# Start-up weight folding: new order of the fold and copy-out steps on the tensor, scalar and vector engines

A Trainium2 kernel in raw Bass, reviewed for correctness before it was run.

## The reference

~~~python
import numpy as np
import jax
import jax.numpy as jnp
def _softmax(x, axis=-1):
    return jax.nn.softmax(x, axis=axis)
def _gelu(x):
    return jax.nn.gelu(x, approximate=True)
def _silu(x):
    return jax.nn.silu(x)
def _sigmoid(x):
    return jax.nn.sigmoid(x)
def _layernorm(x, axis=-1, eps=1e-05):
    m = jnp.mean(x, axis=axis, keepdims=True)
    v = jnp.var(x, axis=axis, keepdims=True)
    return (x - m) / jnp.sqrt(v + eps)
def _scatter_add(tgt, idx, src, axis=0):
    return tgt.at[idx].add(src)
def _segment_sum(src, seg, n):
    return jax.ops.segment_sum(src, seg, n)
kernel_name = 'mk_xattn_ffn_d1_seqx_r8_f4d3d4'
def setup_inputs(seed: int=0):
    np.random.seed(seed)
    _w = jnp.asarray
    def _rec_inputs():
        import jax
        import jax.numpy as jnp
        _rk = jax.random.key(seed)
        x = -0.0002928 + 1 * jax.random.normal(jax.random.fold_in(_rk, 1), (64, 64, 256), jnp.float32)
        _lenS = 64 - jax.random.randint(jax.random.fold_in(_rk, 7), (64,), 0, max(1, 64 // 4) + 1, jnp.int32)
        _lenS2 = 64 - jax.random.randint(jax.random.fold_in(_rk, 8), (64,), 0, max(1, 64 // 4) + 1, jnp.int32)
        _ctx_512P = jax.random.normal(jax.random.fold_in(_rk, 11), (64, 16, 64), jnp.float32)
        _ctx_512c = jax.random.dirichlet(jax.random.fold_in(_rk, 511), 0.3 * jnp.ones((16,), jnp.float32), (64, 64))
        _ctx_512t = jnp.einsum('bsk,bkd->bsd', _ctx_512c, _ctx_512P)
        _ctx_512t = _ctx_512t * jax.lax.rsqrt(jnp.mean(jnp.square(_ctx_512t)) + 1e-12) * 0.953939
        ctx_512 = 0.000227908 + 0.99994 * (_ctx_512t + 0.3 * jax.random.normal(jax.random.fold_in(_rk, 611), (64, 64, 64), jnp.float32))
        return (x, ctx_512)
    x, ctx_512 = _rec_inputs()
    def _L0_xattn_setup():
        import jax, jax.numpy as jnp
        import numpy as np
        B, S, L = (2, 128, 128)
        DIM_Q, H, K, D_C, D_CQ, R = (256, 16, 128, 64, 192, 64)
        def _rope_tables(seq_len, dim, dtype):
            inv_freq = 1.0 / 10000.0 ** (jnp.arange(0, dim, 2, dtype=dtype) / dim)
            t = jnp.arange(seq_len, dtype=dtype)
            freqs = t[:, None] * inv_freq[None, :]
            sin = jnp.repeat(jnp.sin(freqs), 2, axis=-1)
            cos = jnp.repeat(jnp.cos(freqs), 2, axis=-1)
            return (sin, cos)
        def _rotate_half(x):
            h = x.shape[-1] // 2
            return jnp.concatenate([-x[..., h:], x[..., :h]], axis=-1)
        key = jax.random.key(seed)
        ks = jax.random.split(key, 8)
        s_in = 1.0 / np.sqrt(DIM_Q)
        s_k = 1.0 / np.sqrt(K)
        s_cq = 1.0 / np.sqrt(D_CQ)
        s_c = 1.0 / np.sqrt(D_C)
        return {'hidden_q': jax.random.normal(ks[0], (B, S, DIM_Q), jnp.float32), 'kv_c': jax.random.normal(ks[1], (B, L, D_C), jnp.float32), 'Wq': jax.random.normal(ks[2], (H * K, DIM_Q), jnp.float32) * s_in, 'w_kc_q': jax.random.normal(ks[3], (H, K, D_CQ), jnp.float32) * s_k, 'w_kc_kv': jax.random.normal(ks[4], (H, K, D_C), jnp.float32) * s_k, 'W_qr': jax.random.normal(ks[5], (H, D_CQ, R), jnp.float32) * s_cq / np.sqrt(R), 'W_kr': jax.random.normal(ks[6], (H, D_C, R), jnp.float32) * s_c, 'Wo': jax.random.normal(ks[7], (DIM_Q, H * K), jnp.float32) * s_k}
    _L0_xattn_all = _L0_xattn_setup()
    _L0_xattn_in = {k: v for k, v in _L0_xattn_all.items() if k in ('Wq', 'w_kc_q', 'w_kc_kv', 'W_qr', 'W_kr', 'Wo')}
    del _L0_xattn_all
    def _L0_ffn_setup():
        import jax, jax.numpy as jnp
        import numpy as np
        EPS_NORM = 1e-12
        EPS_Q = 1e-05
        def simple_rmsnorm(x):
            d = x.shape[-1]
            n = jnp.maximum(jnp.linalg.norm(x, axis=-1, keepdims=True), EPS_NORM)
            return x / n * jnp.sqrt(jnp.asarray(d, x.dtype))
        def activation_quant(x):
            scale = 127.0 / jnp.clip(jnp.max(jnp.abs(x), axis=-1, keepdims=True), EPS_Q, None)
            return jnp.clip(jnp.round(x * scale), -128.0, 127.0) / scale
        def weight_quant(w):
            scale = 1.0 / jnp.clip(jnp.mean(jnp.abs(w)), EPS_Q, None)
            return jnp.clip(jnp.round(w * scale), -1.0, 1.0) / scale
        def bitlinear158(x, w):
            xn = simple_rmsnorm(x)
            xq = xn + jax.lax.stop_gradient(activation_quant(xn) - xn)
            wq = w + jax.lax.stop_gradient(weight_quant(w) - w)
            return jnp.einsum('bsd,od->bso', xq, wq)
        key = jax.random.key(seed)
        k1, k2, k3 = jax.random.split(key, 3)
        dim, inner = (256, 1024)
        x = jax.random.normal(k1, (4, 256, dim), dtype=jnp.float32)
        w1 = jax.random.normal(k2, (inner, dim), dtype=jnp.float32) * 0.02
        w2 = jax.random.normal(k3, (dim, inner), dtype=jnp.float32) * 0.02
        return {'x': x, 'w1': w1, 'w2': w2}
    _L0_ffn_all = _L0_ffn_setup()
    _L0_ffn_in = {k: v for k, v in _L0_ffn_all.items() if k in ('w1', 'w2')}
    del _L0_ffn_all
    return {'x': x, 'ctx_512': ctx_512, 'L0_xattn_Wq': _L0_xattn_in['Wq'], 'L0_xattn_w_kc_q': _L0_xattn_in['w_kc_q'], 'L0_xattn_w_kc_kv': _L0_xattn_in['w_kc_kv'], 'L0_xattn_W_qr': _L0_xattn_in['W_qr'], 'L0_xattn_W_kr': _L0_xattn_in['W_kr'], 'L0_xattn_Wo': _L0_xattn_in['Wo'], 'L0_ffn_w1': _L0_ffn_in['w1'], 'L0_ffn_w2': _L0_ffn_in['w2']}
def reference(x, ctx_512, L0_xattn_Wq, L0_xattn_w_kc_q, L0_xattn_w_kc_kv, L0_xattn_W_qr, L0_xattn_W_kr, L0_xattn_Wo, L0_ffn_w1, L0_ffn_w2):
    import jax
    import jax.numpy as jnp
    def _L0_xattn_ref(hidden_q, kv_c, Wq, w_kc_q, w_kc_kv, W_qr, W_kr, Wo):
        import jax, jax.numpy as jnp
        import numpy as np
        B, S, L = (2, 128, 128)
        DIM_Q, H, K, D_C, D_CQ, R = (256, 16, 128, 64, 192, 64)
        def _rope_tables(seq_len, dim, dtype):
            inv_freq = 1.0 / 10000.0 ** (jnp.arange(0, dim, 2, dtype=dtype) / dim)
            t = jnp.arange(seq_len, dtype=dtype)
            freqs = t[:, None] * inv_freq[None, :]
            sin = jnp.repeat(jnp.sin(freqs), 2, axis=-1)
            cos = jnp.repeat(jnp.cos(freqs), 2, axis=-1)
            return (sin, cos)
        def _rotate_half(x):
            h = x.shape[-1] // 2
            return jnp.concatenate([-x[..., h:], x[..., :h]], axis=-1)
        b, s, _ = hidden_q.shape
        l = kv_c.shape[1]
        q_hk = (hidden_q @ Wq.T).reshape(b, s, H, K)
        q_big = jnp.einsum('bshk,hkq->bshq', q_hk, w_kc_q)
        sin, cos = _rope_tables(l, D_C, kv_c.dtype)
        kv_rope = kv_c * cos[None] + _rotate_half(kv_c) * sin[None]
        q_r = jnp.einsum('bshq,hqr->bhsr', q_big, W_qr)
        k_r = jnp.einsum('bld,hdr->bhlr', kv_rope, W_kr)
        scores = jnp.einsum('bhsr,bhlr->bhsl', q_r, k_r)
        attn = jax.nn.softmax(scores, axis=-1)
        ctx_c = jnp.einsum('bhsl,bld->bhsd', attn, kv_rope)
        ctx_lat = jnp.einsum('bhsd,hkd->bshk', ctx_c, w_kc_kv)
        out = ctx_lat.reshape(b, s, H * K) @ Wo.T
        return out
    def _L0_ffn_ref(x, w1, w2):
        import jax, jax.numpy as jnp
        import numpy as np
        EPS_NORM = 1e-12
        EPS_Q = 1e-05
        def simple_rmsnorm(x):
            d = x.shape[-1]
            n = jnp.maximum(jnp.linalg.norm(x, axis=-1, keepdims=True), EPS_NORM)
            return x / n * jnp.sqrt(jnp.asarray(d, x.dtype))
        def activation_quant(x):
            scale = 127.0 / jnp.clip(jnp.max(jnp.abs(x), axis=-1, keepdims=True), EPS_Q, None)
            return jnp.clip(jnp.round(x * scale), -128.0, 127.0) / scale
        def weight_quant(w):
            scale = 1.0 / jnp.clip(jnp.mean(jnp.abs(w)), EPS_Q, None)
            return jnp.clip(jnp.round(w * scale), -1.0, 1.0) / scale
        def bitlinear158(x, w):
            xn = simple_rmsnorm(x)
            xq = xn + jax.lax.stop_gradient(activation_quant(xn) - xn)
            wq = w + jax.lax.stop_gradient(weight_quant(w) - w)
            return jnp.einsum('bsd,od->bso', xq, wq)
        h = bitlinear158(x, w1)
        h = jax.nn.gelu(h, approximate=False)
        return bitlinear158(h, w2)
    x = x + _L0_xattn_ref(_layernorm(x, axis=-1), ctx_512, L0_xattn_Wq, L0_xattn_w_kc_q, L0_xattn_w_kc_kv, L0_xattn_W_qr, L0_xattn_W_kr, L0_xattn_Wo)
    x = x + _L0_ffn_ref(_layernorm(x, axis=-1), L0_ffn_w1, L0_ffn_w2)
    return x
_drawn_inputs = setup_inputs
def setup_inputs(seed=0):
    import zlib
    import numpy as np
    out = dict(_drawn_inputs(seed))
    spreads = {}
    factors = {}
    for name, (base, spread) in spreads.items():
        noise = np.random.default_rng([zlib.crc32(name.encode()), seed]).standard_normal(out[name].shape)
        drawn = base * np.exp(spread * noise) if base else spread * noise
        out[name] = jnp.asarray(drawn.astype(out[name].dtype))
    for name, factor in factors.items():
        out[name] = (out[name] * factor).astype(out[name].dtype)
    return out
~~~

## The kernel before

This version passed the check below.

Parts that the change does not touch are left out, as marked.

~~~python
from contextlib import ExitStack
import numpy as np
import concourse.bass as bass
from concourse import mybir
F32 = mybir.dt.float32
F32R = mybir.dt.float32r
BF16 = mybir.dt.bfloat16
I32 = mybir.dt.int32
ALU = mybir.AluOpType
ACT = mybir.ActivationFunctionType
AX = mybir.AxisListType
P = 128
B, S, D = 64, 64, 256
L, DC = 64, 64
H, K = 16, 128
DCQ, R = 192, 64
F = 1024
HP = H // 2
KC = D // P
FC = F // P
NT = B * S // P
BB = 4
NB = B // BB
TB = BB * S
SLOTS = HP * 2
MAGIC = 1.5 * 2.0 ** 23
EPS_LN = 1e-5
EPS_Q = 1e-5
EPS_N = 1e-12
GT = 4
NG = NT // GT
GR = 4
GB = 4
RSTD_STEPS = 4
PART = 8
WARM = 16
SHARED = 24
KR = 8
YR = 4
LAST = NT + 10
def norm_count(j):
    return sum(6 if 2 <= i < NB else 4 for i in range(j + 1))
def build(nc, x, kv, wq, wk_t, wqr, wkr_t, wkv, wo_t, w1_t, w2_t, consts, out):
    with ExitStack() as ctx:
# ... lines 45 to 134 left out
        ps = [ctx.enter_context(nc.psum_tensor(f"ps{i}", [P, 512], F32)) for i in range(4)]
        hps = [ctx.enter_context(nc.psum_tensor(f"hps{i}", [P, 1024], F32)) for i in range(2)]
        bank = [ps[0][:, :], ps[1][:, :], ps[2][:, :], ps[3][:, :],
                hps[0][:, 0:512], hps[0][:, 512:1024], hps[1][:, 0:512], hps[1][:, 512:1024]]
        QB, CB, SB, T, O = bank[0:2], bank[2:4], bank[4:6], bank[6], bank[7]
        rinv_d = nc.dram_tensor("rinv_d", [2, 2, 2, 512], F32, kind="Internal").ap()
# ... lines 141 to 151 left out
        sem = {n: ctx.enter_context(nc.semaphore(n)) for n in names}
# ... lines 153 to 166 left out
        STATS = (8, 10, 12, 15, 18, 21, 24, 26, 28, 30, 32)
# ... lines 168 to 196 left out
        FOLD = [CB[0], CB[1], O, O]
        USES = [("k", 0), ("e",), ("x", 0), ("a", 0), ("a", 1), ("q", 0, 0), ("q", 0, 1), ("x", 1), ("q", 0, 2), ("q", 0, 3)]
# ... lines 199 to 234 left out
        FB, DB, AT = bank[2:4], bank[4:6], [bank[6], bank[7], bank[2], bank[3]]
# ... lines 236 to 261 left out
        with nc.Block() as block:
# ... lines 263 to 448 left out
                    if n == 4 or n % 2 and 7 <= n < 16:
                        reciprocal_deviations(pool, n // 2)
                    if n % 2 == 0 and tile(n + 4):
                        norm_x(pool, n + 4)
                        norm_x(pool, n + 5)
                    if n % 2 == 0 and 0 <= n - 9 < SHARED:
                        g_round(n - 9)
                    if n == 2:
                        ternary_1()
                    if n in (3, 4):
                        round_2(0, n - 3)
                        round_2(1, n - 3)
            @block.scalar
            def _(act):
                def q_out(k, b):
                    act.wait_ge(sem["queries"], 4 * k + b + 1)
                    at_least(act, sem["scores"], 2 * (k - 1))
                    act.activation(qf[:, k % 2, 2 * b:2 * b + 2, :], turn_bank("q", k, b).rearrange("p (h t) -> p h t", t=TB), ACT.Copy).then_inc(sem["q_copied"], 1)
                def kvt_out(m):
                    act.wait_ge(sem["kvt_turned"], m + 1)
                    at_least(act, sem["scores"], 4 * m - 3)
                    act.activation(kvt[:, 4 * m % KR:4 * m % KR + 4, :], turn_bank("k", m).rearrange("p (i c) -> p i c", c=P), ACT.Copy).then_inc(sem["kvt_copied"], 1)
                def exp(u, b):
                    act.wait_ge(sem["shifted"], 2 * u + b + 1)
                    at_least(act, sem["contexts"], u - 1)
                    at_least(act, sem["quad_sums"], 2 * u + b - 3)
                    act.activation(pe32[:, u % 2, b, :], SB[b], ACT.Exp).then_inc(sem["exp_done"], 1)
                def ctx_hi(u, b):
                    act.wait_ge(sem["ctx_divided"], 2 * u + b + 1)
                    at_least(act, sem["projected"], u - 1)
                    act.activation(ch[:, u % 2, :, b * S:(b + 1) * S], cr[:, :, b * S:(b + 1) * S], ACT.Copy).then_inc(sem["ctx_hi"], 1)
                def square_x(t):
                    act.wait_ge(sem["x_centred"], t + 1)
                    at_least(act, sem["x_squared"], t)
                    at_least(act, sem["g_squared"], t - 4)
                    act.activation(sqj[:, 0:D], yc[:, t % YR, :], ACT.Square, scale=float(D) ** -0.5, accum_out=hscale(stat, t)).then_inc(sem["x_squared"], 1)
                def gelu(t, half):
                    act.wait_ge(sem["hidden"], 2 * t + half + 1)
                    if half == 0:
                        act.wait_ge(sem["norm_steps"], norm_count(t // 2))
                        at_least(act, sem[f"g_rounded{t % 2}"], (t - GB) // 2 + 1)
                        at_least(act, sem["g_maxima"], t - GB + 1)
                        at_least(act, sem["g_squared"], t - GB + 1)
                    act.activation(g[:, t % GB, 512 * half:512 * half + 512], turn_bank("h", t, half), ACT.Gelu, scale=hscale(scl, t)).then_inc(sem["gelu_done"], 1)
                def square_g(t):
                    act.wait_ge(sem["gelu_done"], 2 * t + 2)
                    at_least(act, sem["g_squared"], t)
                    act.wait_ge(sem["x_squared"], min(t + 5, NT))
                    act.activation(sqj[:, :], g[:, t % GB, :], ACT.Square, scale=float(F) ** -0.5, accum_out=gscale(stat, t)).then_inc(sem["g_squared"], 1)
                def w_sum(k, part):
                    w = (w1_s[:, part // 2, 512 * (part % 2):512 * (part % 2) + 512], w2_s[:, 2 * part:2 * part + 2, :].rearrange("p a n -> p (a n)"))[k]
                    if part == 0:
                        act.wait_ge(sem[("w1_loaded", "w2_loaded")[k]], 16)
                    at_least(act, sem["w_abs_sums"], 4 * k + part)
                    act.activation(wabs_s[:, :], w, ACT.Abs, accum_out=wabs[:, k, part:part + 1]).then_inc(sem["w_abs_sums"], 1)
                def b_hi(q):
                    act.wait_ge(sem["b_made"], q + 1)
                    act.activation(bh[:, 2 * q:2 * q + 2, :], FOLD[q].rearrange("p (h d) -> p h d", d=D), ACT.Copy).then_inc(sem["b_hi_done"], 1)
                def t_out(hh):
                    act.wait_ge(sem["t_made"], hh + 1)
                    act.activation(t_s[:, 4 * hh:4 * hh + 4, :], FB[hh].rearrange("p (j k) -> p j k", k=K), ACT.Copy).then_inc(sem["t_copied"], 1)
                def d_out(hh):
                    act.wait_ge(sem["d_made"], 2 * hh + 1)
                    act.activation(d_s[:, 0, 4 * hh:4 * hh + 4, :], DB[0][:, 256 * hh:256 * hh + 256].rearrange("p (j d) -> p j d", d=DC),
                                   ACT.Copy).then_inc(sem["d_act"], 1)
                def at_out(hh):
                    act.wait_ge(sem["at_made"], 2 * hh + 1)
                    act.activation(at_s[:, 4 * hh:4 * hh + 2, :], AT[2 * hh].rearrange("p (j d) -> p j d", d=D), ACT.Copy).then_inc(sem["at_act"], 1)
                def a_hi(q):
                    act.wait_ge(sem["a_made"], q + 1)
                    act.activation(ah[:, q % 2, (q // 2) * 512:(q // 2 + 1) * 512], turned_a(q), ACT.Copy).then_inc(sem["a_hi"], 1)
                def output_weights():
                    act.wait_ge(sem["d_made"], 4)
                    act.dma_start(wkv_s[:, :, :], wkv).then_inc(sem["wkv_loaded"], 16)
                    act.wait_ge(sem["at_made"], 4)
                    act.dma_start(wo_s[:, :, :], wo_t).then_inc(sem["wo_loaded"], 16)
                last_factors(act, 0)
                for e in (1, 0):
                    act.dma_start(wkr_s[R * e:R * e + R, :, :], wkr_t).then_inc(sem["kr_loaded"], 16)
                act.wait_ge(sem["const_set"], 1)
                act.activation(warm[:, NB:NB + 1], ones[:, 0:1], ACT.Exp)
                t_out(0)
                d_out(0)
                kvt_out(0)
                t_out(1)
                at_out(0)
                x_hi(act, 0)
                d_out(1)
                a_hi(0)
                a_hi(1)
                at_out(1)
                output_weights()
                q_out(0, 0)
                a_hi(2)
                a_hi(3)
                q_out(0, 1)
                x_hi(act, 1)
                w_sum(0, 0)
                q_out(0, 2)
                w_sum(0, 1)
                q_out(0, 3)
                w_sum(0, 2)
                w_sum(0, 3)
                for n in range(LAST):
                    k, b = n // 2 + 1, 2 * (n % 2)
                    if n % 2 == 0 and tile(n - 7):
                        gelu(n - 7, 0)
                        gelu(n - 7, 1)
                        if tile(n):
                            act.activation(warm[:, n // 2:n // 2 + 1], ones[:, 0:1], ACT.Exp)
                    if k < NB:
                        q_out(k, b)
                    if n % 2 and k + 1 < NB:
                        x_hi(act, k + 1)
                    if tile(n - 4):
                        square_x(n - 4)
                    if n % 2 and tile(n - 8):
                        square_g(n - 8)
                    if tile(n - 2):
                        ctx_hi(n - 2, 0)
                        ctx_hi(n - 2, 1)
                    if k < NB:
                        q_out(k, b + 1)
                    if tile(n):
                        exp(n, 0)
                        exp(n, 1)
                    if n % 2 == 0 and tile(n - 8):
                        square_g(n - 8)
                    if turns(n):
                        kvt_out((n + 2) // 4)
                    if n == 0:
                        b_hi(0)
                    if n < 3:
                        b_hi(n + 1)
                    if n == 1:
                        for part in range(4):
                            w_sum(1, part)
                    if n % 2 and tile(n - 7):
                        gelu(n - 7, 0)
                        gelu(n - 7, 1)
            @block.tensor
            def _(pe):
                def kv_t(m):
                    free_bank(pe, "k", m)
                    at_least(pe, sem["rope_done"], min((4 * m + 4) // PART, 3))
                    for i in range(4):
                        ins = pe.transpose(turn_bank("k", m)[:, i * P:(i + 1) * P], kvn[:, 4 * m + i:4 * m + i + 2, :].rearrange("p j d -> p (j d)"), ident[:, :])
                    ins.then_inc(sem["kvt_turned"], 1)
                def queries(k, b):
                    if b == 0:
                        pe.wait_ge(sem["xt_lo"], k + 1)
                    if k == 0 and b % 2 == 0:
                        pe.wait_ge(sem["a_lo_done"], b + 2)
                    free_bank(pe, "q", k, b)
                    for j in range(2):
                        o = turn_bank("q", k, b)[:, j * TB:(j + 1) * TB]
                        cols = slice((2 * b + j) * P, (2 * b + j + 1) * P)
                        for c in range(KC):
                            pe.matmul(o, ah[:, c, cols], xh[:, k % 2, c, :], start=(c == 0), stop=False)
                            pe.matmul(o, ah[:, c, cols], xl[:, k % 2, c, :], start=False, stop=False)
                            m = pe.matmul(o, al[:, c, cols], xh[:, k % 2, c, :], start=False, stop=(c == KC - 1))
                    m.then_inc(sem["queries"], 1)
                def scores(u):
                    k = u // 2
                    if u % 2 == 0:
                        pe.wait_ge(sem["q_copied"], 4 * k + 4)
                    pe.wait_ge(sem["kvt_copied"], u // 4 + 1)
                    if u == 0:
                        pe.wait_ge(sem["end_copied"], 1)
                    at_least(pe, sem["exp_done"], 2 * u)
                    for b in range(2):
                        cols = slice((u % 2) * P + b * S, (u % 2) * P + (b + 1) * S)
                        for gg in range(2):
# ... lines 622 to 671 left out
                    if q == 3:
                        pe.wait_ge(sem["b_lo_done"], 3)
                    for j in range(2):
                        for gg in range(2):
                            h = 2 * (2 * q + j) + gg
                            m = pe.matmul(FOLD[q][gg * DC:(gg + 1) * DC, j * D:(j + 1) * D], wkv_s[:, h, :], wo_s[:, h, :], start=True, stop=True,
                                          skip_group_check=True)
                    m.then_inc(sem["b_made"], 1)
                def up(t, half):
                    pe.wait_ge(sem[f"xqt_turned{t % 2}"], 16 * (t // 2 + 1))
                    if t == 0 and half == 0:
                        pe.wait_ge(sem["w_ternary"], 2)
                    free_bank(pe, "h", t, half)
                    for c in range(KC):
                        m = pe.matmul(turn_bank("h", t, half), xqt[:, t % 2, c, :], w1q[:, c, 512 * half:512 * half + 512], start=(c == 0), stop=(c == KC - 1))
                    m.then_inc(sem["hidden"], 1)
                def down(t):
                    pe.wait_ge(sem[f"gqt_turned{t % 2}"], 16 * (t // 2 + 1))
                    pe.wait_ge(sem["residuals"], min(t + 8, NT))
                    if t == 0:
                        pe.wait_ge(sem["w_ternary"], 4)
                    at_least(pe, sem["outputs"], t)
                    for c in range(FC):
                        m = pe.matmul(O[:, D:2 * D], qt[:, t % 2, c, :], w2q[:, c, :], start=(c == 0), stop=(c == FC - 1))
                    m.then_inc(sem["products"], 1)
                def idle(out, times):
                    for i in range(times):
                        pe.matmul(out[:, 0:P], ones[:, :], ones[:, :], start=True, stop=True)
                def first_fold(hh):
                    pe.wait_ge(sem[f"qr_k_loaded{hh}"], 64)
                    for j in range(4):
                        for first in (True, False):
                            for e in range(2):
                                i, h = 2 * j + e, 8 * hh + 2 * j + e
                                rows = slice(R * hh, R * hh + R)
                                w, v = (wqr_a[:, h, :], wk_a[:, h, :]) if first else (wqr_b[rows, i, :], wk_b[rows, i, :])
                                m = pe.matmul(FB[hh][R * e:R * e + R, j * K:(j + 1) * K], w, v, start=first, stop=not first,
                                              skip_group_check=True)
                    m.then_inc(sem["t_made"], 1)
                def second_fold(hh):
                    if hh == 0:
                        pe.wait_ge(sem["kr_loaded"], 32)
                    pe.wait_ge(sem["t_copied"], hh + 1)
                    for j in range(4):
                        for e in range(2):
                            half, o = slice(R * e, R * e + R), 256 * hh + j * DC
                            m = pe.matmul(DB[e][:, o:o + DC], t_s[half, 4 * hh + j, :], wkr_s[half, 8 * hh + 2 * j + e, :],
                                          start=True, stop=True, skip_group_check=True)
                            if j == 3:
                                m.then_inc(sem["d_made"], 1)
                def third_fold(hh):
                    pe.wait_ge(sem[f"wq_loaded{hh}"], 16)
                    pe.wait_ge(sem["d_act"], hh + 1)
                    pe.wait_ge(sem["d_dve"], hh + 1)
                    for j in range(4 * hh, 4 * hh + 4):
                        for e in range(2):
                            m = pe.matmul(AT[j // 2][DC * e:DC * e + DC, (j % 2) * D:(j % 2 + 1) * D], d_s[:, e, j, :], wq_s[:, 2 * j + e, :],
                                          start=True, stop=True, skip_group_check=True)
                        if j % 2:
                            m.then_inc(sem["at_made"], 1)
                def turn_a(q):
                    if q < 2:
                        free_bank(pe, "a", q)
                    if q % 2 == 0:
                        pe.wait_ge(sem["at_act"], q // 2 + 1)
                        pe.wait_ge(sem["at_dve"], q // 2 + 1)
                    for j in range(4):
                        m = pe.transpose(turned_a(q)[:, j * P:(j + 1) * P], at_s[:, 4 * (q // 2) + j, (q % 2) * P:(q % 2 + 1) * P], ident[:, :])
                    m.then_inc(sem["a_made"], 1)
                def end_t():
                    free_bank(pe, "e")
                    pe.wait_ge(sem["const_set"], 2)
                    pe.transpose(turn_bank("e")[:, 0:P], kvn[:, NT - 1:NT + 1, :].rearrange("p j d -> p (j d)"), ident[:, :]).then_inc(sem["end_made"], 1)
                pe.wait_ge(sem["const_set"], 1)
                idle(O, WARM)
                first_fold(0)
                idle(O, 3)
                second_fold(0)
                idle(O, 3)
                pe.wait_ge(sem["ident_loaded"], 16)
                pe.wait_ge(sem["first_turned"], 2)
                kv_t(0)
                end_t()
                idle(O, 2)
                first_fold(1)
                third_fold(0)
                x_t(pe, 0)
                second_fold(1)
                turn_a(0)
                turn_a(1)
                third_fold(1)
                queries(0, 0)
                turn_a(2)
                turn_a(3)
                queries(0, 1)
                x_t(pe, 1)
                queries(0, 2)
                queries(0, 3)
                for n in range(LAST):
                    k, b = n // 2 + 1, 2 * (n % 2)
                    if tile(n):
                        scores(n)
                    if n % 2 == 0 and tile(n - 7):
                        up(n - 7, 0)
                        up(n - 7, 1)
                        if tile(n - 3):
                            project(n - 3, 0)
                        if n <= NT:
                            turned(n)
                    if k < NB:
                        queries(k, b)
                    if n % 2 and k + 1 < NB:
                        x_t(pe, k + 1)
                    if (n % 2 or not tile(n - 7)) and n <= NT:
                        turned(n)
                    if n == 3:
                        pe.wait_ge(sem["b_lo_done"], HP // 2)
                    if tile(n - 3):
                        if n % 2 or not tile(n - 7):
                            project(n - 3, 0)
                        project(n - 3, 1)
                    if 0 < n < 3:
                        fold_out(n + 1)
                    if k < NB:
                        queries(k, b + 1)
                    if n % 2 and tile(n - 7):
                        up(n - 7, 0)
                    if n == 0:
                        idle(CB[0], 8)
                    if n in (0, 2):
                        w_total(n // 2)
                    if tile(n):
                        shifts(n)
                    if n == 0:
                        pe.wait_ge(sem["wkv_loaded"], 16)
                        pe.wait_ge(sem["wo_loaded"], 16)
                        fold_out(0)
                        fold_out(1)
                    if turns(n):
                        kv_t((n + 2) // 4)
                    if tile(n - 1):
                        if n == 1:
                            pe.wait_ge(sem["b_lo_done"], 2)
                        contexts(n - 1)
                    if tile(n - 10):
                        down(n - 10)
                    if n % 2 and tile(n - 7):
                        up(n - 7, 1)
            @block.vector
            def _(dve):
                def quadrant_max(u, b):
                    if b == 0:
                        dve.wait_ge(sem["scores"], u + 1)
                        if u == 0:
                            dve.wait_ge(sem["const_set"], 4)
                    dve.tensor_reduce(red[:, u % 2, 16 * b:16 * b + 16], SB[b].rearrange("p (k s) -> p k s", s=32), AX.X, ALU.max,
                                      apply_transpose=True).then_inc(sem["quad_maxima"], 1)
                def quadrant_sum(u, b):
                    dve.wait_ge(sem["exp_done"], 2 * u + b + 1)
                    if b == 0:
                        at_least(dve, sem["red_turned"], u)
                    dve.tensor_reduce(red[:, (u + 1) % 2, 64 + 16 * b:80 + 16 * b], pe32[:, u % 2, b, :].rearrange("p (k s) -> p k s", s=32),
                                      AX.X, ALU.add, apply_transpose=True).then_inc(sem["quad_sums"], 1)
                def row_max(u):
                    dve.wait_ge(sem["red_turned"], u + 1)
                    at_least(dve, sem[f"shift_rows{u % 2}"], 32 * (u // 2))
                    dve.tensor_reduce(nmax[:, u % 2, :].rearrange("p (g s) -> p g s", s=32),
                                      T[0:32, 0:P].rearrange("p (g a s) -> p g s a", g=2, a=2), AX.X, ALU.max, negate=True).then_inc(sem["row_maxima"], 1)
                def row_sum(u):
                    hi = slice(64, 96)
                    dve.wait_ge(sem["red_turned"], u + 2)
                    dve.tensor_reduce(rs[hi, u % 2, :].rearrange("p (g s) -> p g s", s=32),
                                      T[hi, 0:P].rearrange("p (g a s) -> p g s a", g=2, a=2), AX.X, ALU.add).then_inc(sem["rinv_steps"], 1)
# ... lines 845 to 849 left out
                        dve.wait_ge(sem["contexts"], u + 1)
                        dve.wait_ge(sem["rinv_spread"], 32 * (u + 1))
                        at_least(dve, sem["ctx_lo"], 2 * u)
                    dve.tensor_tensor(cr[:, :, b * S:(b + 1) * S], CB[b].rearrange("p (h s) -> p h s", s=S),
                                      rb[:, b, :].rearrange("p (h s) -> p h s", s=S), ALU.mult).then_inc(sem["ctx_divided"], 1)
                def residual(t):
                    dve.wait_ge(sem["projected"], t + 1)
                    dve.scalar_tensor_tensor(out=xs[:, t, :], in0=O[:, 0:D], scalar=1.0, in1=xs[:, t, :], op0=ALU.mult, op1=ALU.add,
                                             accum_out=xsum[:, t:t + 1]).then_inc(sem["residuals"], 1)
                def x_max(t):
                    dve.wait_ge(sem["x_centred"], t + 1)
                    dve.tensor_reduce(hscale(amax, t), yc[:, t % YR, :], AX.X, ALU.max, apply_absolute_value=True).then_inc(sem["x_maxima"], 1)
                def x_scale(p):
                    c = slice(2 * p, 2 * p + 2)
                    dve.wait_ge(sem["x_maxima"], 2 * p + 2)
                    dve.scalar_tensor_tensor(out=gm[:, c], in0=amax[:, p, 0:2], scalar=FLOOR1, in1=level[:, 0:2], op0=ALU.max, op1=ALU.mult).then_inc(sem["x_scale_steps"], 1)
                    dve.wait_ge(sem["x_scale_steps"], 2 * p + 1)
                    dve.reciprocal(c1[:, c], gm[:, c]).then_inc(sem["x_scale_steps"], 1)
                def g_max(t):
                    dve.wait_ge(sem["gelu_done"], 2 * t + 2)
                    dve.tensor_reduce(gscale(amax, t), g[:, t % GB, :], AX.X, ALU.max, apply_absolute_value=True).then_inc(sem["g_maxima"], 1)
                def g_scale(t):
                    c = slice(t, t + 1)
                    dve.wait_ge(sem["g_maxima"], t + 1)
                    dve.scalar_tensor_tensor(out=gm[:, c], in0=gscale(amax, t), scalar=FLOOR2, in1=level[:, 2:3], op0=ALU.max, op1=ALU.mult).then_inc(sem["g_scale_steps"], 1)
                    dve.wait_ge(sem["g_scale_steps"], 2 * t + 1)
                    dve.reciprocal(c2[:, c], gm[:, c]).then_inc(sem["g_scale_steps"], 1)
                def g_round(t):
                    gt = g[:, t % GB, :]
                    dve.wait_ge(sem["g_scale_steps"], 2 * (t + 1))
                    dve.wait_ge(sem["g_squared"], t + 1)
                    dve.tensor_scalar(gt, gt, c2[:, t:t + 1], MAGIC, ALU.mult, ALU.add).then_inc(sem["g_raised"], 1)
                    dve.wait_ge(sem["g_raised"], (t - SHARED) // 2 + 1)
                    dve.wait_ge(sem["g_rounded1"], t // 2)
                    dve.wait_ge(sem["gqt_turned1"], 16 * (t // 2))
                    dve.tensor_scalar(qb[:, 1, :], gt, 1.0, -MAGIC, ALU.mult, ALU.add).then_inc(sem["g_rounded1"], 1)
                def finish(t):
                    dve.wait_ge(sem["products"], t + 1)
                    dve.wait_ge(sem["norm_steps"], norm_count(t // 2 + 2))
                    at_least(dve, sem[f"out_stored{t % 2}"], 16 * (t // 2))
                    dve.scalar_tensor_tensor(out=yo[:, t % 2, :], in0=O[:, D:2 * D], scalar=gscale(scl, t),
                                             in1=xs[:, t, :], op0=ALU.mult, op1=ALU.add).then_inc(sem["outputs"], 1)
                def w_means(k):
                    c = slice(k, k + 1)
                    dve.wait_ge(sem["w_totals"], k + 1)
                    dve.tensor_reduce(wtotal[:, c], T[:, 2 * P + 4 * k:2 * P + 4 * k + 4], AX.X, ALU.add).then_inc(sem["w_mean_steps"], 1)
                    dve.wait_ge(sem["w_mean_steps"], 4 * k + 1)
                    dve.tensor_scalar(wmean[:, c], wtotal[:, c], 1.0 / (F * D), EPS_Q, ALU.mult, ALU.max).then_inc(sem["w_mean_steps"], 1)
                    dve.tensor_scalar(wfactor[:, 2 * k:2 * k + 2], wtotal[:, c].to_broadcast([P, 2]), 1.0 / (F * D * 127.0), EPS_Q / 127.0,
                                      ALU.mult, ALU.max).then_inc(sem["w_mean_steps"], 1)
                    dve.wait_ge(sem["w_mean_steps"], 4 * k + 2)
                    dve.reciprocal(wscale[:, c], wmean[:, c]).then_inc(sem["w_mean_steps"], 1)
                    dve.wait_ge(sem["w_mean_steps"], 4 * k + 4)
                def ternary(n):
                    if n == 0:
                        dve.tensor_scalar(w1_s[:, :, :], w1_s[:, :, :], wscale[:, 0:1], 1.0, ALU.mult, ALU.min).then_inc(sem["w_rounded"], 1)
                    else:
                        dve.wait_ge(sem["w_rounded"], 1)
                        dve.tensor_scalar(w1_s[:, :, :], w1_s[:, :, :], -1.0, MAGIC, ALU.max, ALU.add).then_inc(sem["w_rounded"], 1)
                def clip_2(c):
                    dve.wait_ge(sem["w2_rounded"], c + 3)
                    dve.tensor_scalar(w2q[:, 4 * c:4 * c + 4, :], w2_s[:, 4 * c:4 * c + 4, :], 1.0, -1.0, ALU.min, ALU.max).then_inc(sem["w_ternary"], 1)
                def b_lo(q):
                    dve.wait_ge(sem["b_hi_done"], q + 1)
                    dve.tensor_tensor(bl[:, 2 * q:2 * q + 2, :].rearrange("p h d -> p (h d)"), FOLD[q],
                                      bh[:, 2 * q:2 * q + 2, :].bitcast(F32).rearrange("p h d -> p (h d)"), ALU.subtract).then_inc(sem["b_lo_done"], 1)
                def d_out(hh):
                    dve.wait_ge(sem["d_made"], 2 * hh + 2)
                    dve.tensor_copy(d_s[:, 1, 4 * hh:4 * hh + 4, :], DB[1][:, 256 * hh:256 * hh + 256].rearrange("p (j d) -> p j d", d=DC)).then_inc(sem["d_dve"], 1)
                def at_out(hh):
                    dve.wait_ge(sem["at_made"], 2 * hh + 2)
                    dve.tensor_copy(at_s[:, 4 * hh + 2:4 * hh + 4, :], AT[2 * hh + 1].rearrange("p (j d) -> p j d", d=D)).then_inc(sem["at_dve"], 1)
                def a_lo(q):
                    dve.wait_ge(sem["a_hi"], q + 1)
                    o = slice((q // 2) * 512, (q // 2 + 1) * 512)
                    dve.tensor_tensor(al[:, q % 2, o], turned_a(q), ah[:, q % 2, o].bitcast(F32), ALU.subtract).then_inc(sem["a_lo_done"], 1)
                dve.wait_ge(sem["turn_loaded"], 16)
                dve.wait_ge(sem["kv_loaded"], 16)
                rope(dve, 0, sem["first_steps"]).then_inc(sem["first_turned"], 1)
                dve.wait_ge(sem["first_turned"], 1)
                dve.tensor_copy(kvn[:, NT, :], kvn[:, 0, :]).then_inc(sem["first_turned"], 1)
                statistics(dve, 0, 4)
                d_out(0)
                dve.wait_ge(sem["end_made"], 1)
                dve.tensor_copy(kvt[:, KR - 1, :], turn_bank("e")[:, 0:P]).then_inc(sem["end_copied"], 1)
                at_out(0)
                x_lo(dve, 0)
                d_out(1)
                a_lo(0)
                a_lo(1)
                dve.wait_ge(sem["em_loaded"], 32)
                dve.tensor_copy(em[:, :], em_s[:, :]).then_inc(sem["em_set"], 1)
                at_out(1)
                statistics(dve, 4, 6)
                a_lo(2)
                a_lo(3)
                x_lo(dve, 1)
                statistics(dve, 6, 8)
                for n in range(LAST):
                    k = n // 2 + 1
                    if tile(n):
                        quadrant_max(n, 0)
                        quadrant_max(n, 1)
                    if tile(n):
                        row_max(n)
                    if tile(n - 1):
                        row_sum(n - 1)
                    if tile(n - 4):
                        x_max(n - 4)
                    if tile(n - 2):
                        divide(n - 2, 0)
                        divide(n - 2, 1)
                    if n % 2 and k + 1 < NB:
                        x_lo(dve, k + 1)
                    if tile(n - 3):
                        residual(n - 3)
                    if n % 2 and tile(n - 5):
                        x_scale((n - 5) // 2)
                    if tile(n - 8):
                        g_max(n - 8)
                        g_scale(n - 8)
                        if n % 2 and n - 8 >= SHARED:
                            g_round(n - 8)
                    if n in (0, 2):
                        w_means(n // 2)
                    if n < 2:
                        ternary(n)
                    if n in (5, 6):
                        clip_2(n - 5)
                    if 2 <= n < 12:
                        statistics(dve, STATS[n - 2], STATS[n - 1])
                    if tile(n):
                        quadrant_sum(n, 0)
                        quadrant_sum(n, 1)
                    if tile(n - 10):
                        finish(n - 10)
                    if n == 0:
                        b_lo(0)
                    if n < 3:
                        b_lo(n + 1)
def _constants():
    inv = (1.0 / np.float32(10000.0) ** (np.arange(0, DC, 2, dtype=np.float32) / np.float32(DC))).astype(np.float32)
    a = np.arange(L, dtype=np.float32)[:, None] * inv[None, :]
    sin, cos = np.repeat(np.sin(a), 2, axis=-1), np.repeat(np.cos(a), 2, axis=-1)
    sin[:, :DC // 2] *= -1
    c = np.zeros((P, 2 * DC + 2 * BB * P + P), np.float32)
    c[:, 0:DC], c[:, DC:2 * DC] = np.tile(cos, (2, 1)), np.tile(sin, (2, 1))
    for b in range(BB):
        for gg in range(2):
            at = 2 * DC + b * P + gg * 64
            c[BB * gg + b, at:at + 64] = 1
            at += BB * P
            c[BB * gg + b, at:at + 64] = 1
            c[2 * BB + BB * gg + b, at:at + 64] = 1
    c[:, 2 * DC + 2 * BB * P:] = np.eye(P, dtype=np.float32)
    return c
def kernel(x, ctx_512, L0_xattn_Wq, L0_xattn_w_kc_q, L0_xattn_w_kc_kv, L0_xattn_W_qr, L0_xattn_W_kr, L0_xattn_Wo, L0_ffn_w1, L0_ffn_w2):
    import concourse.bacc as _bacc
    from concourse.bass_utils import run_bass_kernel_spmd as _run
    def lay(a, shape, axes):
        return np.ascontiguousarray(np.asarray(a).reshape(shape).transpose(axes))
    ins = {
        "x": lay(x, (NT, P, D), (1, 0, 2)),
        "kv": lay(ctx_512, (B // 2, P, DC), (1, 0, 2)),
        "wq": lay(L0_xattn_Wq, (H, K, D), (1, 0, 2)),
        "wk_t": lay(L0_xattn_w_kc_q, (H, K, DCQ), (2, 0, 1)),
        "wqr": lay(L0_xattn_W_qr, (H, DCQ, R), (1, 0, 2)),
        "wkr_t": lay(L0_xattn_W_kr, (H, DC, R), (2, 0, 1)),
        "wkv": lay(L0_xattn_w_kc_kv, (H, K, DC), (1, 0, 2)),
        "wo_t": lay(L0_xattn_Wo, (D, H, K), (2, 1, 0)),
        "w1_t": lay(L0_ffn_w1, (F, D), (1, 0)),
        "w2_t": lay(L0_ffn_w2, (D, F), (1, 0)),
        "consts": _constants(),
    }
    nc = _bacc.Bacc("TRN2", target_bir_lowering=False, num_devices=1)
    aps = {n: nc.dram_tensor(n, a.shape, mybir.dt.from_np(a.dtype), kind="ExternalInput").ap() for n, a in ins.items()}
    aps["out"] = nc.dram_tensor("out", (P, NT, D), F32, kind="ExternalOutput").ap()
# ... lines 1027 to 1031 left out
~~~

## The change

The start-up phase folds the query and key weights through three chained matmul stages, in two halves. The change runs the second half of stage two directly after the second half of stage one, so the tensor engine does useful work while the `wq` load for stage three is still arriving. Three dummy matmuls cover the scalar engine's copy of the stage-one result. The two `d_out(1)` copies move ahead of `at_out(0)` to match the new order.

~~~diff
--- before.py
+++ after.py
@@ -530,11 +530,11 @@
                 t_out(0)
                 d_out(0)
                 kvt_out(0)
                 t_out(1)
+                d_out(1)
                 at_out(0)
                 x_hi(act, 0)
-                d_out(1)
                 a_hi(0)
                 a_hi(1)
                 at_out(1)
                 output_weights()
@@ -753,11 +753,12 @@
                 kv_t(0)
                 end_t()
                 idle(O, 2)
                 first_fold(1)
+                idle(O, 3)
+                second_fold(1)
                 third_fold(0)
                 x_t(pe, 0)
-                second_fold(1)
                 turn_a(0)
                 turn_a(1)
                 third_fold(1)
                 queries(0, 0)
@@ -931,11 +932,11 @@
                 statistics(dve, 0, 4)
                 d_out(0)
                 dve.wait_ge(sem["end_made"], 1)
                 dve.tensor_copy(kvt[:, KR - 1, :], turn_bank("e")[:, 0:P]).then_inc(sem["end_copied"], 1)
+                d_out(1)
                 at_out(0)
                 x_lo(dve, 0)
-                d_out(1)
                 a_lo(0)
                 a_lo(1)
                 dve.wait_ge(sem["em_loaded"], 32)
                 dve.tensor_copy(em[:, :], em_s[:, :]).then_inc(sem["em_set"], 1)
~~~

## The check

The check is the build for the chip, then a run in the instruction-level simulator with its race detector on. The run must end, and the outputs must be finite and agree with the reference within bounds. The ways it can end:

A. it passes
B. a data race: two accesses to the same memory (SBUF, PSUM or DRAM) that nothing orders, a PSUM bank conflict among them
C. a semaphore race: a wait that different increments can meet, or an increment or clear that is not ordered with a wait and can change what the wait sees
D. deadlock or hang: instructions wait on each other for ever, whether the build finds the cycle, the simulator stops, or the run times out
E. NaN or inf turns up in an output or on the way
F. wrong values: finite, but they differ from the reference by more than the check allows
G. a read of memory that was never written or still holds another tile's data, or an access out of bounds
H. the build refuses the kernel: no space, an operand or instruction that the hardware rules do not allow, or a check of the builder such as low-precision accumulation
I. the chip stops the program with an error

## The review, before the run

**Least trusted place: bank 5 (`DB[1]`) between the vector engine's `d_out(0)` and the tensor engine's `second_fold(1)`.**

`DB = bank[4:6]`. `second_fold(hh)` writes `DB[e][:, o:o + DC]` with `o = 256 * hh + j * DC`. Half 0 therefore fills columns 0–255 and half 1 fills columns 256–511 of the same two banks, on all 128 partitions.

Half 0 is read out by two engines. The scalar engine reads `DB[0]` and raises `d_act`. The vector engine reads `DB[1][:, 256 * hh:256 * hh + 256]` and raises `d_dve`.

Before the change, `third_fold(0)` stood ahead of `second_fold(1)`. Its `pe.wait_ge(sem["d_act"], hh + 1)` and `pe.wait_ge(sem["d_dve"], hh + 1)` held the tensor engine until both readers of half 0 had finished. After the change those waits come after `second_fold(1)`.

The only wait left inside `second_fold(1)` is `pe.wait_ge(sem["t_copied"], hh + 1)`, that is, `t_copied >= 2`.

- **`DB[0]`, scalar engine: ordered.** The second `t_copied` comes from `t_out(1)`, and the scalar stream is `t_out(0)`, `d_out(0)`, `kvt_out(0)`, `t_out(1)`. The read of bank 4 precedes it.
- **`DB[1]`, vector engine: no order found.** `t_out(1)` waits for `t_made >= 2`, which the tensor engine raises. `kvt_out(0)` waits for `kvt_turned`, also from the tensor engine.
- **Other tensor-engine waits after `second_fold(0)`.** These are `ident_loaded`, `first_turned >= 2`, `const_set >= 2` and `qr_k_loaded1`. `first_turned` reaches 2 before `statistics(dve, 0, 4)`, hence before `d_out(0)`. `end_copied` follows `d_out(0)`, but the only shown tensor-engine wait on it is in `scores(0)`. `free_bank` for `k` and `e`, the first two entries of `USES`, should have no earlier user to wait for.

So the vector engine may still be in `statistics(dve, 0, 4)` or reading bank 5 when the tensor engine writes columns 256–511 of it. The bytes are disjoint, but bank and partitions are the same. The Trainium skill's "PSUM — Partial Sum Buffer" says a tensor-engine write and a vector-engine access to one bank and quadrant collide even at disjoint columns, without arbitration.

The code elsewhere respects this. `down` waits `residuals >= min(t + 8, NT)` although it writes only `O[:, D:2 * D]`, while `residual` reads `O[:, 0:D]`. The three dummy matmuls add time but no order.

**Checked and found safe**

- `idle(O, 3)` writes bank 7 before `third_fold(0)` writes `AT[1]` there. Both are on the tensor engine, and no reader of bank 7 is pending.
- `FB[1]` (bank 3) is read by `t_out(1)`. `second_fold(1)` waits for that copy, so `third_fold(1)` may reuse bank 3 as `AT[3]`.
- `d_made` counts 1, 2 for half 0 and 3, 4 for half 1. `d_out(1)` waits for 3 on the scalar engine and 4 on the vector engine, and both are met before `third_fold(0)`.
- `at_made`, `a_hi` and `a_lo_done` keep their counts. `third_fold(1)` still waits for `d_act >= 2` and `d_dve >= 2`.
- No deadlock: `t_out(1)` needs only `first_fold(1)`, and both `d_out(1)` copies need only `second_fold(1)`. That fold waits for nothing placed after those copies.
- `output_weights` still waits for all four `d_made` and then all four `at_made`, so its loads start no earlier than the folds they follow.
- Shapes, dtypes and arithmetic are unchanged. Values stay right if the accesses happen not to overlap.

**Remaining doubt.** The omitted lines could gate a load or a constant on `d_dve`, which seems unlikely. A detector that needs real overlap in time might miss the pair, because `d_out(0)` may finish long before the second half of the weights arrives.

Chances: A 0.15, B 0.77, C 0.01, D 0.02, E 0.01, F 0.02, G 0.01, H 0.005, I 0.005.

Forecast: B

## The result

The version failed with a data race.

~~~text
PsumBankConflict: PSUM bank conflict (core 0): PE WRITE(hps0) and the earlier DVE READ(hps0) both use PSUM bank 5, partitions 0-31, and nothing orders them: the earlier instruction is DVE instruction #14 and engine PE is only synchronized with DVE instructions through #5. Two engines may not access one 2048-byte PSUM bank within the same 32-partition quadrant at the same time, reads included and whether or not their bytes overlap (here partitions 0-127 on DVE and 0-127 on PE): the bank is one single-ported RAM per partition and the hardware does not arbitrate. On trn2 the NEFF runs to completion and NRT reports TRAINIUM_NC_ERROR_TYPE_PSUM_COLLISION (NRT_EXEC_COMPLETED_WITH_ERR, code 1004), a colliding read can return corrupted data and a colliding Activation or DVE write is mostly dropped; measured for every pairing of a PE write, an Activation read or write and a DVE read or write in one block, clean across quadrants and across banks. Order the two with a semaphore wait, or put them on different banks. (neuron-cc's scheduler fences such pairs, in a pass concourse does not run; Tile serializes the accesses to each PSUM bank.)
Prior Instruction I-6485 : DVE TensorCopy wait:S[d_made]>=2 out=[dt.float32@d_s_115_set+512:[[1024, 128], [1, 256]]] in=[dt.float32@hps0_set+512:[[1024, 128], [1, 256]]]  update:S[d_dve]++1
Current Instruction I-3258 :  PE Matmult out=[dt.float32@hps0_set+768:[[1024, 128], [1, 64]]] in=[dt.float32@wkr_s_123_set+66112:[[1024, 64], [1, 64]], dt.float32@t_s_114_set+66048:[[1024, 64], [1, 128]]] start_tensor_calc=True stop_tensor_calc=True tile_size=(64, 128) tile_position=(64, 0) 
~~~

## The repair

A later version passed the same check. Against the failing version:

~~~diff
--- before.py
+++ after.py
@@ -706,18 +706,21 @@
                                 rows = slice(R * hh, R * hh + R)
                                 w, v = (wqr_a[:, h, :], wk_a[:, h, :]) if first else (wqr_b[rows, i, :], wk_b[rows, i, :])
                                 m = pe.matmul(FB[hh][R * e:R * e + R, j * K:(j + 1) * K], w, v, start=first, stop=not first,
                                               skip_group_check=True)
                     m.then_inc(sem["t_made"], 1)
                 def second_fold(hh):
                     if hh == 0:
                         pe.wait_ge(sem["kr_loaded"], 32)
                     pe.wait_ge(sem["t_copied"], hh + 1)
+                    if hh == 1:
+                        pe.wait_ge(sem["d_act"], 1)
+                        pe.wait_ge(sem["d_dve"], 1)
                     for j in range(4):
                         for e in range(2):
                             half, o = slice(R * e, R * e + R), 256 * hh + j * DC
                             m = pe.matmul(DB[e][:, o:o + DC], t_s[half, 4 * hh + j, :], wkr_s[half, 8 * hh + 2 * j + e, :],
                                           start=True, stop=True, skip_group_check=True)
                             if j == 3:
                                 m.then_inc(sem["d_made"], 1)
                 def third_fold(hh):
                     pe.wait_ge(sem[f"wq_loaded{hh}"], 16)
@@ -923,22 +926,22 @@
                 def a_lo(q):
                     dve.wait_ge(sem["a_hi"], q + 1)
                     o = slice((q // 2) * 512, (q // 2 + 1) * 512)
                     dve.tensor_tensor(al[:, q % 2, o], turned_a(q), ah[:, q % 2, o].bitcast(F32), ALU.subtract).then_inc(sem["a_lo_done"], 1)
                 dve.wait_ge(sem["turn_loaded"], 16)
                 dve.wait_ge(sem["kv_loaded"], 16)
                 rope(dve, 0, sem["first_steps"]).then_inc(sem["first_turned"], 1)
                 dve.wait_ge(sem["first_turned"], 1)
                 dve.tensor_copy(kvn[:, NT, :], kvn[:, 0, :]).then_inc(sem["first_turned"], 1)
-                statistics(dve, 0, 4)
                 d_out(0)
                 dve.wait_ge(sem["end_made"], 1)
                 dve.tensor_copy(kvt[:, KR - 1, :], turn_bank("e")[:, 0:P]).then_inc(sem["end_copied"], 1)
+                statistics(dve, 0, 4)
                 d_out(1)
                 at_out(0)
                 x_lo(dve, 0)
                 a_lo(0)
                 a_lo(1)
                 dve.wait_ge(sem["em_loaded"], 32)
                 dve.tensor_copy(em[:, :], em_s[:, :]).then_inc(sem["em_set"], 1)
                 at_out(1)
                 statistics(dve, 4, 6)
~~~

## Which parts matter

Each of these was run through the same check:

- only the part of the repair at lines 715 to 715 (from `for j in range(4):`) of the failing version: passed the check
- only the part of the repair at lines 932 to 932 (from `statistics(dve, 0, 4)`) of the failing version: failed with a data race, as before
- only the part of the repair at lines 936 to 936 (from `d_out(1)`) of the failing version: failed with a data race ("RaceCondition: Single-core race (core 0) / READ(st6_59) without proper synchronization with prior op WRITE(st6_59) which is DVE instruction #16, but this READ is only synchronized with DVE instructions through #11. / Prior Instruction I-6489 : DVE BNStats wait:S[x_loaded0]>=16 out=[dt.float32@st6_59_set:[[24, 128], [1, 6]]] in=[dt.float32@xs_49_set:[[8192, 128], [1, 256]]]  update:S[bn_stats]++1")

## Why

The fault is the new position of `second_fold(1)` on the tensor engine, in front of `third_fold(0)`.

`DB = bank[4:6]`, so `DB[1]` is `hps0[:, 512:1024]`, which is bank 5. `second_fold(hh)` writes columns `o = 256 * hh + j * DC`. Half 0 and half 1 thus share one bank on all 128 partitions, at disjoint columns. The vector engine's `d_out(0)` reads half 0 of that bank and raises `d_dve`.

Before the change, `third_fold(0)` came first, and its `pe.wait_ge(sem["d_dve"], hh + 1)` held the tensor engine until that read was done. After the change this wait stands behind `second_fold(1)`. What remains in front is `t_copied >= 2`, raised by the scalar engine, whose `t_out(1)` waits only for `t_made`. Earlier, the tensor engine waits for `first_turned >= 2`, but the vector engine raises that before `statistics(dve, 0, 4)` and `d_out(0)`. No shown wait reaches `d_out(0)`.

The message names exactly this pair:

- **Read.** The TensorCopy waits `S[d_made]>=2`, reads `hps0_set+512` over 256 columns and updates `S[d_dve]`. That is `d_out(0)`.
- **Write.** The Matmult writes `hps0_set+768`, and 768 = 512 + 256 + 0, so `e = 1`, `hh = 1`, `j = 0`. The `wkr_s` offset agrees: 66112 − 64·1024 = 576 = 9·64, and `8 * hh + 2 * j + e` is 9. The `t_s` offset gives 512 = 4·128, which is `4 * hh + j` = 4.

The tool says the tensor engine is synchronized with the vector engine only through #5, while the read is #14. This fits `first_turned` as the last vector event waited for. The numbers cannot be counted out, because the bodies of `rope` and `statistics` are left out.

The three dummy matmuls of `idle(O, 3)` carry no wait, so they add time and no order.

The cure is the `if hh == 1:` block in `second_fold`. Alone, it passed the check. `d_dve >= 1` means `d_out(0)` has completed, since that is the first increment of `d_dve`. It restores the lost order, so it removes the fault and does not merely quiet the checker. It adds no cycle in the shown code: the vector engine's `d_out(0)` itself waits for `d_made >= 2` and the scalar engine's for `d_made >= 1`, and `second_fold(0)` supplies both earlier in the tensor stream.

The `d_act` wait in that block looks redundant. In the scalar stream `d_out(0)` precedes `t_out(1)`, so `t_copied >= 2` already covers bank 4. The `e = 0` write to bank 4 comes just before the reported matmul in code order and was not the one reported. A repair with `d_dve` alone was not run.

Moving `statistics(dve, 0, 4)` has no part in the cure. Taking it out of its old place alone failed as before: an earlier read is still an unordered read. Adding it at the new place alone runs the call twice. The check then stopped at `st6_59`, on a BNStats write and a read ordered only through an earlier vector instruction. That comes from the doubled call and says nothing about bank 5. As part of the full repair, the move lets `d_out(0)` run sooner, so the tensor engine should wait less. No timing is shown.

The evidence does not settle whether the two accesses overlapped in time in the simulator. The message speaks of missing order.

## On a chip

It could do harm: the Trainium skill's "PSUM — Partial Sum Buffer" says a tensor-engine write and a vector-engine read of one bank and quadrant collide even at disjoint columns, that the run ends with status 1004, and that the colliding read mostly returns wrong data, here in `d_s`. It can happen where the two overlap in time, and nothing shown settles how often they would.

## The review in hindsight

The review named the fault, the bank, both instructions and the letter. The deciding step was to ask which waits had stood in front of `second_fold(1)` before the move: "After the change those waits come after `second_fold(1)`." It then took each remaining tensor-engine wait in turn. It found that `first_turned` reaches 2 ahead of `d_out(0)` and that the only shown tensor-engine wait on `end_copied` is in `scores(0)`; the body of `free_bank` is left out.

Separating bank 4 from bank 5 was also right. The scalar stream's own order covers `DB[0]`, and the tool reported only bank 5. The doubt about "A detector that needs real overlap in time" did not come true, as the message rests on missing order. It was rightly kept as a doubt.

## What to carry to other kernels

When a producer step is moved ahead of another on one engine, list the waits that stood in front of it and check which of them now come after. A wait written for one step can guard a later step as well. In PSUM, compare by bank and quadrant: one engine's write beside another engine's read in other columns of the same bank and quadrant still needs to be ordered by semaphores. Dummy work, or an earlier start of the reader, gives time and no order. Here only the added waits passed alone.
